# A change to a kernel

A Trainium2 kernel in raw Bass. Each change is traced through the code before it is run; then its result is given, and at the end why.

## The inputs

From the reference program:

~~~python
kernel_name = 'mk_conv_preact_d2_conv_nchw192_10dd82'
~~~

The reference program's inputs, by name, type and shape:

~~~text
x: float32 [4, 192, 64, 64]
L0_conv_gn_gamma: float32 [192]
L0_conv_gn_beta: float32 [192]
L0_conv_in_proj_w: float32 [768, 192]
L0_conv_conv1d_w: float32 [384, 4]
L0_conv_conv1d_b: float32 [384]
L0_conv_x_proj_w: float32 [44, 384]
L0_conv_dt_proj_w: float32 [384, 12]
L0_conv_dt_proj_b: float32 [384]
L0_conv_A_log: float32 [384, 16]
L0_conv_Dskip: float32 [384]
L0_conv_le_w: float32 [384, 1, 3, 3]
L0_conv_out_proj_w: float32 [192, 384]
L0_conv_proj_out_w: float32 [192, 192]
L1_conv_w_qkv: float32 [576, 192]
L1_conv_b_qkv: float32 [576]
L1_conv_w_dw: float32 [576, 1, 3, 3]
L1_conv_b_dw: float32 [576]
L1_conv_w_proj: float32 [192, 192]
L1_conv_b_proj: float32 [192]
L1_conv_temperature: float32 [4, 1, 1]
~~~

## The kernel

This version passes the check below. Parts that the changes do not touch are left out, as marked.

~~~python
from contextlib import ExitStack
import concourse.bass as bass
import numpy as np
from concourse import mybir
F32 = mybir.dt.float32
F16 = mybir.dt.float16
ALU = mybir.AluOpType
ACT = mybir.ActivationFunctionType
ds = bass.ds
C = 192
H = W = 64
L = H * W
# ... lines 13 to 15 left out
DB = DIN // 128
# ... lines 17 to 21 left out
BANK = 512
NCH = L // BANK
ROWS = BANK // W
TC = 1024
NTC = L // TC
# ... lines 27 to 42 left out
class Phase:
# ... lines 44 to 54 left out
    def ps(self, name, shape):
# ... lines 56 to 60 left out
def setup(nc, io, keep):
    with Phase(nc, "setup") as ph:
# ... lines 63 to 66 left out
        comb_ps = ph.ps("comb", [128, DB, BANK])
# ... lines 68 to 85 left out
        with nc.Block() as block:
# ... lines 87 to 103 left out
            def _(dve):
                dve.wait_ge(loaded, 16 * len(loads))
                dve.tensor_scalar(keep["le"][:, :, 4:5], keep["le"][:, :, 4:5], 1.0, None, ALU.add)
# ... lines 107 to 111 left out
                dve.tensor_scalar(tabs[:, :], tabs[:, :], -1.0, SHIFT_FREE, ALU.mult, ALU.add).then_inc(tmp, 1)
# ... lines 113 to 125 left out
class GroupNorm:
    EPS = 1e-5
    def __init__(self, ph, keep, x, ps, whole):
        self.keep, self.x, self.ps, self.whole = keep, x, ps, whole
# ... lines 130 to 144 left out
    def tensor(self, pe):
        pe.wait_ge(self.rows, 1)
        pe.matmul(self.ps[0:CB, 0:2 * NCB], self.keep["group_mean"][:, :],
                  self.chan[:, :, :].rearrange("p a b -> p (a b)"), start=True, stop=True).then_inc(self.means, 1)
        if self.whole:
            pe.wait_ge(self.rows, 2)
            for k in range(NCB):
                mm = pe.matmul(self.ps[0:CB, 0:2], self.keep["all_mean"][:, :], self.chan[:, :, k],
# ... lines 153 to 155 left out
        act.wait_ge(self.var, 1)
        act.activation(self.std[:, :], self.tmp[:, :], ACT.Sqrt).then_inc(self.root, 1)
        if self.whole:
            act.wait_ge(self.var, 2)
            act.activation(self.std[:, 0:1], self.tmp[:, 0:1], ACT.Sqrt).then_inc(self.root, 1)
    def vector(self, dve):
        step = Count(self.step)
        def then(ins):
            dve.wait_ge(self.step, step.on(ins))
        for k in range(NCB):
            for c in range(NCH):
                if self.x_in and c % (NCH // 2) == 0:
                    dve.wait_ge(self.x_in[2 * k + c // (NCH // 2)], 16)
                ins = dve.bn_stats(self.chunk_stats[:, k, c, :], self.x[:, k, c * BANK:(c + 1) * BANK])
        then(ins)
        for k in range(NCB):
            ins = dve.bn_aggr(self.mv[:, k, :], self.chunk_stats[:, k, :, :].rearrange("p c s -> p (c s)"))
        then(ins)
        mean, var = self.mv[:, :, 0], self.mv[:, :, 1]
        step.on(dve.tensor_copy(self.chan[:, 0, :], mean))
        then(dve.tensor_tensor(self.tmp[:, :], mean, mean, ALU.mult))
        dve.tensor_tensor(self.chan[:, 1, :], self.tmp[:, :], var, ALU.add).then_inc(self.rows, 1)
        dve.wait_ge(self.rows, 1)
        dve.wait_ge(self.means, 1)
        then(dve.tensor_copy(self.grp[:, :, :], self.ps[0:CB, 0:2 * NCB].rearrange("p (a b) -> p a b", a=2)))
        gm, gsq = self.grp[:, 0, :], self.grp[:, 1, :]
        then(dve.tensor_tensor(self.std[:, :], gm, gm, ALU.mult))
        dve.scalar_tensor_tensor(self.tmp[:, :], gsq, self.EPS, self.std[:, :], ALU.add, ALU.subtract).then_inc(self.var, 1)
        dve.wait_ge(self.var, 1)
        dve.wait_ge(self.root, 1)
        then(dve.reciprocal(self.scale[:, :], self.std[:, :]))
        then(dve.scalar_tensor_tensor(self.shift[:, :], gm, -1.0, self.scale[:, :], ALU.mult, ALU.mult))
        if not self.whole:
            return
        then(dve.tensor_tensor(self.tmp[:, :], mean, self.scale[:, :], ALU.mult))
        then(dve.tensor_tensor(self.chan[:, 0, :], self.tmp[:, :], self.shift[:, :], ALU.add))
        then(dve.tensor_tensor(self.tmp[:, :], self.chan[:, 0, :], self.chan[:, 0, :], ALU.mult))
        then(dve.tensor_tensor(self.chan[:, 1, :], self.scale[:, :], self.scale[:, :], ALU.mult))
        then(dve.tensor_tensor(self.chan[:, 1, :], self.chan[:, 1, :], var, ALU.mult))
        dve.tensor_tensor(self.chan[:, 1, :], self.chan[:, 1, :], self.tmp[:, :], ALU.add).then_inc(self.rows, 1)
        dve.wait_ge(self.rows, 2)
        dve.wait_ge(self.means, 2)
        then(dve.tensor_copy(self.tot[:, :], self.ps[0:CB, 0:2]))
        then(dve.tensor_tensor(self.std[:, 0:1], self.tot[:, 0:1], self.tot[:, 0:1], ALU.mult))
        dve.scalar_tensor_tensor(self.tmp[:, 0:1], self.tot[:, 1:2], self.EPS, self.std[:, 0:1],
                                 ALU.add, ALU.subtract).then_inc(self.var, 1)
        dve.wait_ge(self.var, 2)
        dve.wait_ge(self.root, 2)
        then(dve.reciprocal(self.std[:, 1:2], self.std[:, 0:1]))
        gamma, beta = self.keep["chan"][:, 0, :], self.keep["chan"][:, 1, :]
        r = self.std[:, 1:2]
        then(dve.scalar_tensor_tensor(self.scale[:, :], self.scale[:, :], r, gamma, ALU.mult, ALU.mult))
        then(dve.tensor_scalar(self.shift[:, :], self.shift[:, :], self.tot[:, 0:1], r, ALU.subtract, ALU.mult))
        then(dve.tensor_tensor(self.shift[:, :], self.shift[:, :], gamma, ALU.mult))
        then(dve.tensor_tensor(self.shift[:, :], self.shift[:, :], beta, ALU.add))
def layer0_project(nc, io, keep, dram, b):
    with Phase(nc, "l0pre") as ph:
        x = ph.sb("x", [CB, NCB, L])
        w_in = ph.sb("in_proj", [CB, NCB, 2 * DIN])
        u_raw = ph.sb("u_raw", [128, 2, L + 3])
        u_c = ph.sb("u_conv", [128, DB, L])
        z_s = ph.sb("z_silu", [128, 2, L])
        dbl = ph.sb("dbl", [DTR + 2 * NST, L])
        ps = ph.ps("ps", [128, 8, BANK])
        gn = GroupNorm(ph, keep, x, ps[:, 0, :], True)
        w_in_in, x_norm = ph.sem("w_in_loaded"), ph.sem("x_norm")
        tile_done, tile_read = ph.sem("tile_done"), ph.sem("tile_read")
        pads, conv, u_ready = ph.sem("pads"), ph.sem("conv"), ph.sem("u_ready")
        z_stored = [ph.sem("z_stored0"), ph.sem("z_stored1")]
        xp_done, dbl_ready = ph.sem("x_proj_done"), ph.sem("dbl_ready")
        dt_done, dt_read, dt_abs = ph.sem("dt_done"), ph.sem("dt_read"), ph.sem("dt_abs")
        e_ready, w_ready, ln_ready = ph.sem("e_ready"), ph.sem("w_ready"), ph.sem("ln_ready")
        tap_done, half_ready, rest_ready = ph.sem("tap_done"), ph.sem("half_ready"), ph.sem("rest_ready")
        delta_ready = ph.sem("delta_ready")
        delta_stored = [ph.sem(f"delta_stored{i}") for i in range(4)]
        u_stored, bc_stored = ph.sem("u_stored"), ph.sem("bc_stored")
        NT = 2 * DB * NCH
        NEARLY = (DB + 1) * NCH
        NQ = DB * NTC
        NSETS = 4
# ... lines 236 to 241 stand in the diff
                load_image(sp, x, io["x"][ds(b, 1)].rearrange("a (k p) l -> p (a k) l", p=CB), gn.x_in)
                sp.dma_start(w_in[:, :, :], io["in_proj_t"]).then_inc(w_in_in, 16)
                for m in range(DB):
                    sp.wait_ge(u_ready, m + 1)
                    sp.dma_start(dram["u"][m], u_c[:, m, :]).then_inc(u_stored, 16)
                sp.wait_ge(dbl_ready, NCH)
                sp.dma_start(dram["bc"], dbl[DTR:, :]).then_inc(bc_stored, 16)
                for q in range(NQ):
                    m, c = divmod(q, NTC)
                    sp.wait_ge(delta_ready, q + 1)
                    sp.dma_start(dram["delta"][m][:, c * TC:(c + 1) * TC], views[q % NSETS][2]
                                 ).then_inc(delta_stored[q % NSETS], 16)
                sp.wait_ge(u_stored, 16 * DB)
                sp.wait_ge(bc_stored, 16)
                sp.wait_ge(z_stored[0], 32)
                sp.wait_ge(z_stored[1], 16)
                for s in delta_stored:
                    sp.wait_ge(s, 16 * NQ // NSETS)
            @block.tensor
            def _(pe):
                gn.tensor(pe)
                pe.wait_ge(w_in_in, 16)
                pe.wait_ge(x_norm, NCB)
                def project(t):
                    m, c = divmod(t, NCH)
                    if t >= 4:
                        pe.wait_ge(tile_read, t - 3)
                    if t == NEARLY:
                        pe.wait_ge(dbl_ready, NCH)
                    for k in range(NCB):
                        mm = pe.matmul(ps[:, t % 4, :], w_in[:, k, m * 128:(m + 1) * 128],
                                       x[:, k, c * BANK:(c + 1) * BANK], start=(k == 0), stop=(k == NCB - 1))
                    mm.then_inc(tile_done, 1)
                for t in range(NEARLY):
                    project(t)
                pe.wait_ge(u_ready, DB)
                for c in range(NCH):
                    if c >= 4:
                        pe.wait_ge(dbl_ready, c - 3)
                    for k in range(DB):
                        mm = pe.matmul(ps[0:DTR + 2 * NST, 4 + c % 4, :], keep["x_proj"][:, k, :],
                                       u_c[:, k, c * BANK:(c + 1) * BANK], start=(k == 0), stop=(k == DB - 1))
                    mm.then_inc(xp_done, 1)
                pe.wait_ge(dbl_ready, NCH)
                for q in range(NQ):
# ... lines 287 to 292 stand in the diff
                                       dbl[0:DTR, col:col + BANK], start=True, stop=True)
                    mm.then_inc(dt_done, 1)
                    if q % 4 == 3:
                        for t in share(q // 4, NQ // 4, NT - NEARLY):
                            project(NEARLY + t)
            @block.scalar
            def _(act):
                gn.scalar(act)
                def unload_u(m):
                    if m == 0:
                        act.wait_ge(pads, 1)
                    if m >= 2:
                        act.wait_ge(conv, 2 * (m - 1))
                    for c in range(NCH):
                        t = m * NCH + c
                        act.wait_ge(tile_done, t + 1)
                        src = ps[:, t % 4, :].rearrange("p (r two w) -> p r two w", two=2, w=W)
                        dst = u_raw[:, m % 2, 3 + c * BANK:3 + (c + 1) * BANK].rearrange(
                            "p (r two w) -> p r two w", two=2, w=W)
                        act.activation(dst[:, :, 0, :], src[:, :, 0, :], ACT.Copy)
                        act.activation(dst[:, :, 1, :], src[:, :, 1, ::-1], ACT.Copy).then_inc(tile_read, 1)
                def silu_u(m):
                    act.wait_ge(conv, 2 * (m + 1))
                    act.activation(u_c[:, m, :], u_c[:, m, :], ACT.Silu, bias=conv_b[:, m:m + 1]).then_inc(u_ready, 1)
                def silu_z(t):
                    m, c = t // NCH - DB, t % NCH
                    if m >= 2 and c == 0:
                        act.wait_ge(z_stored[m % 2], 16)
                    act.wait_ge(tile_done, t + 1)
                    act.activation(z_s[:, m % 2, c * BANK:(c + 1) * BANK], ps[:, t % 4, :], ACT.Silu).then_inc(tile_read, 1)
                    if c == NCH - 1:
                        act.wait_ge(tile_read, t + 1)
                        act.dma_start(dram["z"][m], z_s[:, m % 2, :]).then_inc(z_stored[m % 2], 16)
                unload_u(0)
                unload_u(1)
                silu_u(0)
                unload_u(2)
                silu_u(1)
                for t in range(DB * NCH, NEARLY):
                    silu_z(t)
# ... lines 333 to 339 stand in the diff
                        act.wait_ge(delta_stored[q % NSETS], 16 * (q // NSETS))
# ... lines 341 to 347 stand in the diff
                    buf = views[q % NSETS]
                    act.wait_ge(w_ready, q + 1)
                    act.activation(buf[2], buf[1], ACT.Ln).then_inc(ln_ready, 1)
                for q in range(0, NQ + 2, 2):
                    if q < NQ:
                        softplus_front(q)
                        softplus_front(q + 1)
                    if q >= 2:
                        softplus_ln(q - 2)
                        softplus_ln(q - 1)
                    if q % 4 == 2 and q < NQ:
                        for t in share(q // 4, NQ // 4, NT - NEARLY):
                            silu_z(NEARLY + t)
            @block.vector
            def _(dve):
                dve.memset(u_raw[:, :, 0:3], 0.0).then_inc(pads, 1)
                gn.vector(dve)
                for k in range(NCB):
                    dve.tensor_scalar(x[:, k, :], x[:, k, :], gn.scale[:, k:k + 1], gn.shift[:, k:k + 1],
                                      ALU.mult, ALU.add).then_inc(x_norm, 1)
                tap = Count(tap_done)
                for m in range(DB):
                    order = [(k, half) for half in range(2) for k in range(4)]
                    last = {}
                    for k, half in order if m == 0 else sorted(order):
                        lo = half * L // 2
                        dst = u_c[:, m, lo:lo + L // 2]
                        src = u_raw[:, m % 2, lo + k:lo + k + L // 2]
                        w = conv_w[:, k, m:m + 1]
                        if k == 0:
                            dve.wait_ge(tile_read, NCH * m + NCH // 2 * (half + 1))
                            ins = dve.tensor_scalar(dst, src, w, None, ALU.mult)
                        else:
                            dve.wait_ge(tap_done, last[half])
                            ins = dve.scalar_tensor_tensor(dst, src, w, dst, ALU.mult, ALU.add)
                        if k < 3:
                            last[half] = tap.on(ins)
                        else:
                            ins.then_inc(conv, 1)
# ... lines 387 to 392 stand in the diff
                    dve.tensor_scalar(buf[1], buf[0], 1.0, None, ALU.add).then_inc(w_ready, 1)
                def correct(q):
                    buf = views[q % NSETS]
                    dve.wait_ge(w_ready, q + 1)
                    dve.scalar_tensor_tensor(buf[0], buf[1], -1.0, buf[0], ALU.add, ALU.subtract).then_inc(half_ready, 1)
                    dve.wait_ge(half_ready, q + 1)
                    dve.wait_ge(dt_read, q + 1)
                    dve.tensor_tensor(buf[3], buf[3], buf[0], ALU.subtract).then_inc(rest_ready, 1)
                def finish(q):
                    buf = views[q % NSETS]
                    dve.wait_ge(rest_ready, q + 1)
# ... lines 404 to 409 stand in the diff
                        finish(i)
                    for i in (q, q + 1) if q < NQ else ():
                        correct(i)
class Attention:
    def __init__(self, ph, keep, dram, b, units, s_bufs, o_bufs):
        self.keep, self.units, self.steps = keep, units, len(units) * KT
        self.s_bufs, self.o_bufs = s_bufs, o_bufs
        self.order = list(dict.fromkeys(h for h, _ in units))
        self.kv_bufs, self.q_bufs = min(2, len(self.order)), min(2, len(units))
        if not units:
            return
        pick = lambda name: dram[name][ds(b, 1)]
        self.dq = pick("q").rearrange("a s c l -> (a s) c l")
        self.dk = pick("k").rearrange("a s c l -> (a s) c l")
        self.dv = pick("v").rearrange("a h p t c -> (a h) p t c")
        self.do = pick("o").rearrange("a c l -> (a c) l")
        self.dden = pick("den").rearrange("a h l -> (a h) l")
        self.k = ph.sb("k", [2 * HD, self.kv_bufs, L], F16)
        self.v = ph.sb("v", [128, self.kv_bufs, KT, VROW])
        self.q = ph.sb("q", [2 * HD, self.q_bufs, 2, TC], F16)
        self.p = ph.sb("p", [128, 3, TC])
        self.o = ph.sb("o", [VROW + HD + 1, o_bufs, BANK])
        self.s_ps = ph.ps("s", [128, s_bufs, TC])
        self.o_ps = ph.ps("o", [128, o_bufs, BANK])
        self.loaded = [ph.sem(f"attn_in{i}") for i in range(2)]
        self.loads = [0, 0]
        self.ones, self.s_ready, self.p_ready = ph.sem("v_ones"), ph.sem("s_ready"), ph.sem("p_ready")
        self.pv_done, self.o_ready = ph.sem("pv_done"), ph.sem("o_ready")
        self.stored = [ph.sem(f"o_stored{i}") for i in range(o_bufs)]
    def unit(self, i):
        h, chunk = self.units[i]
        return slice(h * HD, (h + 1) * HD), chunk * TC, self.order.index(h) % self.kv_bufs, i % self.q_bufs
    def new_head(self, i):
        return i == 0 or self.units[i][0] != self.units[i - 1][0]
    def need(self, i):
        return sum(16 * (7 if self.new_head(j) else 4) for j in range(i % 2, i + 1, 2))
    def load(self, sp, i):
        rows, col, kv, qb = self.unit(i)
        sem = self.loaded[i % 2]
        if i >= 2:
            sp.wait_ge(self.pv_done, KT * (i - 1))
        for half in range(2):
            dst = slice(half * HD, (half + 1) * HD)
            if self.new_head(i):
                sp.dma_start(self.k[dst, kv, :], self.dk[half, rows, :]).then_inc(sem, 16)
            for part in range(2):
                sp.dma_start(self.q[dst, qb, part, :], self.dq[part, rows, ds(col, TC)]).then_inc(sem, 16)
        if self.new_head(i):
            sp.dma_start(self.v[:, kv, :, 0:HD], self.dv[self.units[i][0]]).then_inc(sem, 16)
    def store(self, sp, i):
        rows, col, _, _ = self.unit(i)
        h, buf = self.units[i][0], i % self.o_bufs
        sp.wait_ge(self.o_ready, i + 1)
        for half in range(2):
            sp.dma_start(self.do[rows, ds(col + half * BANK, BANK)],
                         self.o[half * VROW:half * VROW + HD, buf, :]).then_inc(self.stored[buf], 16)
            sp.dma_start(self.dden[h:h + 1, ds(col + half * BANK, BANK)],
                         self.o[half * VROW + HD:half * VROW + HD + 1, buf, :]).then_inc(self.stored[buf], 16)
    def end(self, sp):
        for buf in range(self.o_bufs if self.units else 0):
            sp.wait_ge(self.stored[buf], 64 * len(range(buf, len(self.units), self.o_bufs)))
    def ones_beside_v(self, pool):
        if self.units:
            pool.memset(self.v[:, :, :, HD + 1:], 0.0)
            pool.memset(self.v[:, :, :, HD:HD + 1], 1.0).then_inc(self.ones, 1)
    def scores(self, pe, g):
        i, t = divmod(g, KT)
        _, _, kv, qb = self.unit(i)
        if t == 0:
            pe.wait_ge(self.loaded[i % 2], self.need(i))
        if g >= self.s_bufs:
            pe.wait_ge(self.p_ready, g - self.s_bufs + 1)
        for half in range(2):
            cols = slice(half * BANK, (half + 1) * BANK)
            for part in range(2):
                mm = pe.matmul(self.s_ps[:, g % self.s_bufs, cols], self.k[:, kv, t * 128:(t + 1) * 128],
                               self.q[:, qb, part, cols], start=(part == 0), stop=(part == 1))
        mm.then_inc(self.s_ready, 1)
    def weigh(self, pe, g):
        i, t = divmod(g, KT)
# ... lines 490 to 506 left out
    def scalar(self, act, g):
# ... lines 508 to 511 left out
        act.activation(self.p[:, g % 3, :], self.s_ps[:, g % self.s_bufs, :], ACT.Exp,
                       bias=self.keep["temp"][:, 1, h:h + 1], scale=self.keep["temp"][:, 0, h:h + 1]
# ... lines 514 to 530 left out
def scan_alone(nc, keep, dram):
    with Phase(nc, "scan") as ph:
        NS = NST * DB
        ALL = NS * NTC
# ... lines 535 to 547 left out
        sums = ph.ps("y", [128, YS, TC])
# ... lines 549 to 574 left out
        with nc.Block(no_gpsimd_drain=True) as block:
            @block.sync
            def _(sp):
# ... lines 578 to 581 left out
                for a in range(1, NST * NTC):
# ... lines 583 to 587 left out
                    if n == R + 2 and j + 1 < NTC:
                        for m in range(DB):
                            load_chunk(sp, j + 1, m)
                for m in range(DB):
                    store_y(sp, (NTC - 1) * DB + m)
                for m in range(DB):
                    sp.wait_ge(y_stored[m], 16 * NTC)
# ... lines 595 to 613 left out
            def _(act):
                def decay(s):
                    j, n, m, _ = split(s)
                    if n == 0:
                        act.wait_ge(chunk_in[j % 2][m], 32 * (j // 2 + 1))
                    act.activation(da[:, s % R, :], delta[:, j % 2, m, :], ACT.Exp,
                                   scale=keep["a"][:, m, n:n + 1]).then_inc(da_ready, 1)
                for s in range(R):
                    decay(s)
                act.wait_ge(prepared, 1)
                for s in range(ALL):
# ... lines 625 to 628 left out
                    if s + R < ALL:
                        decay(s + R)
# ... lines 631 to 636 left out
            def _(dve):
# ... lines 638 to 651 left out
                def recur(s):
# ... lines 653 to 658 left out
                    dve.tensor_tensor_scan(h[:, s % R, :], da[:, s % R, :], dbu[:, s % R, :], carry[:, col:col + 1],
                                           ALU.mult, ALU.add).then_inc(h_ready, 1)
# ... lines 661 to 678 left out
def scan_and_attend(nc, keep, dram, b, scan, units):
    with Phase(nc, "mix") as ph:
        att = Attention(ph, keep, dram, b, units, *((2, 1) if scan else (3, 2)))
        NS = NST * DB
        ALL = NS * NTC
# ... lines 684 to 692 left out
        if scan:
# ... lines 694 to 699 left out
            h = ph.ps("h", [128, 3, BANK])
            carry = ph.sb("carry", [128, NS])
        swap_at = [min(NST * NTC * (2 * i + 1) // (2 * NU) + BCS, NST * NTC - 1) for i in range(NU)]
# ... lines 703 to 727 left out
        with nc.Block(no_gpsimd_drain=True) as block:
            @block.sync
            def _(sp):
# ... lines 731 to 735 left out
                if scan:
# ... lines 737 to 740 left out
                    for a in range(1, NST * NTC):
# ... lines 742 to 744 left out
                        if a % NST == 4 and a // NST + 1 < NTC:
# ... lines 746 to 749 left out
                    store_y(sp, NTC - 1)
# ... lines 751 to 755 left out
                if scan:
                    for i in range(2):
                        sp.wait_ge(y_stored[i], 16 * DB * len(range(i, NTC, 2)))
# ... lines 759 to 764 left out
            def _(act):
                def decay(s):
                    j, n, m, _ = split(s)
                    if n == 0:
                        act.wait_ge(chunk_in[j % 2][m], 32 * (j // 2 + 1))
                    if s >= 3:
                        act.wait_ge(h_ready, (s - 2) * PIECES)
                    act.activation(da[:, s % 3, :], delta[:, j % 2, m, :], ACT.Exp,
                                   scale=keep["a"][:, m, n:n + 1]).then_inc(da_ready, 1)
# ... lines 774 to 776 left out
                if scan:
                    for s in range(ahead):
                        decay(s)
                for g in range(NG):
                    if scan:
                        for s in share(g, NG, ALL - ahead):
                            decay(s + ahead)
# ... lines 784 to 787 left out
            def _(pool):
# ... lines 789 to 791 left out
                for q in range(ALL * PIECES):
# ... lines 793 to 799 left out
                    pool.tensor_tensor(y[:, j % 2, m, cols], y[:, j % 2, m, cols], hc[:, s % 3, cols],
                                       ALU.add).then_inc(y_done, 1)
            @block.vector
            def _(dve):
# ... lines 804 to 830 left out
                def recur(q):
# ... lines 832 to 837 left out
                    elif s >= NS:
                        dve.wait_ge(carried, q - NS * PIECES + PIECES)
                    dve.tensor_tensor_scan(h[:, q % 3, :], da[:, s % 3, cols], h[:, q % 3, :], carry[:, col:col + 1],
                                           ALU.mult, ALU.add).then_inc(h_ready, 1)
# ... lines 842 to 864 left out
def layer0_finish(nc, io, keep, dram, x, b, units):
    with Phase(nc, "l0post") as ph:
# ... lines 867 to 870 left out
        ps = ph.ps("ps", [128, 3, BANK])
# ... lines 872 to 878 left out
        NT = NTC * NCB * PER
# ... lines 880 to 884 left out
        with nc.Block(no_gpsimd_drain=True) as block:
            @block.sync
            def _(sp):
# ... lines 888 to 901 left out
                for quarter in range(NTC):
# ... lines 903 to 905 left out
                sp.wait_ge(stored, 16 * NTC)
# ... lines 907 to 914 left out
            def _(pe):
                for g in range(att.steps):
                    att.tensor(pe, g)
                for t in range(NT):
# ... lines 919 to 922 left out
                    for k in range(DB):
                        mm = pe.matmul(ps[0:CB, t % 3, :], keep["w_out"][:, k, mo * CB:(mo + 1) * CB],
# ... lines 925 to 933 left out
            def _(dve):
# ... lines 935 to 943 left out
                def convolve(places, between={}):
# ... lines 945 to 950 left out
                    for k in range(9):
                        for quarter, m in places:
# ... lines 953 to 958 left out
                            else:
                                dve.wait_ge(tap, last[quarter, m])
                                ins = dve.scalar_tensor_tensor(dst, src, w, dst, ALU.mult, ALU.add)
# ... lines 962 to 967 left out
                def residual(t):
                    _, mo, cols, _ = place(t)
                    dve.wait_ge(tile_done, t + 1)
                    dve.tensor_tensor(x[:, mo, cols], ps[0:CB, t % 3, :], x[:, mo, cols], ALU.add).then_inc(x1_ready, 1)
# ... lines 972 to 980 left out
                rest = [(quarter, m) for quarter in range(2, NTC) for m in range(DB)]
# ... lines 982 to 995 left out
def layer1_project(nc, io, keep, dram, x, b, units):
    with Phase(nc, "l1pre") as ph:
# ... lines 998 to 1011 left out
        ps = ph.ps("ps", [128, 2, BANK])
        ss_ps = ph.ps("ss", [128, BANK])
        gn = GroupNorm(ph, keep, x, ps[:, 0, :], False)
# ... lines 1015 to 1026 left out
        if units:
# ... lines 1028 to 1031 left out
            views = [[att.p[0:CB, i, :] for i in range(3)],
                     [v_flat[:, 0:NCB * BANK], v_flat[:, NCB * BANK:2 * NCB * BANK], fin_x[:, :]]]
            fin_o, fin_r, fin_x1 = ([views[i][k].rearrange("p (k l) -> p k l", k=NCB) for i in range(2)] for k in range(3))
# ... lines 1035 to 1071 left out
        with nc.Block(no_gpsimd_drain=True) as block:
# ... lines 1073 to 1117 left out
            def _(pe):
                def project(j, steps):
# ... lines 1120 to 1122 left out
                    for c in range(NCH):
# ... lines 1124 to 1126 left out
                        for k in range(NCB):
                            mm = pe.matmul(ps[0:CB, t % 2, :], w_qkv[:, k, j * CB:(j + 1) * CB],
# ... lines 1129 to 1132 left out
                def lengths(j):
# ... lines 1134 to 1136 left out
                    for c in range(NTC):
                        pe.wait_ge(sq_ready, j * NTC + c + 1)
# ... lines 1139 to 1147 left out
                def turn_v(j, g):
# ... lines 1149 to 1154 left out
                    for i in range(4):
                        col = (4 * g + i) * 128
                        mm = pe.transpose(ps[:, t % 2, i * CB:(i + 1) * CB], qkv[:, j % 2, col:col + 128],
                                          keep["ident"][0:CB, 0:CB])
                    mm.then_inc(tile_done, 1)
                def finish(i, mo):
# ... lines 1161 to 1163 left out
                    for k in range(NCB):
                        pe.matmul(ps[0:CB, t % 2, :], keep["w_proj"][:, k, mo * CB:(mo + 1) * CB], fin_o[i % 2][:, k, :],
                                  start=(k == 0), stop=False)
                    pe.matmul(ps[0:CB, t % 2, :], keep["ident"][0:CB, 0:CB], fin_x1[i % 2][:, mo, :],
                              start=False, stop=True).then_inc(tile_done, 1)
                for what, arg in plan():
# ... lines 1170 to 1172 left out
                    elif what == "norm":
                        gn.tensor(pe)
                    elif what == "project":
                        project(*arg)
                    elif what == "square":
# ... lines 1178 to 1183 left out
            def _(act):
                def unload(j, steps):
# ... lines 1186 to 1189 left out
                    for c in range(NCH):
                        t = j * NCH + c
                        act.wait_ge(tile_done, t + 1)
                        act.activation(pad[:, j % 2, 1 + c * ROWS:1 + (c + 1) * ROWS, 1:W + 1],
                                       ps[0:CB, t % 2, :].rearrange("p (r w) -> p r w", w=W), ACT.Identity,
                                       bias=b_qkv[:, j:j + 1]).then_inc(tile_read, 1)
# ... lines 1196 to 1204 left out
                def lengths(j):
                    act.wait_ge(conv, j + 1)
                    for c in range(NTC):
                        i = j * NTC + c
# ... lines 1209 to 1211 left out
                    act.wait_ge(ss_done, NTC * (j + 1))
# ... lines 1213 to 1220 left out
                for what, arg in plan():
# ... lines 1222 to 1224 left out
                    elif what == "norm":
                        gn.scalar(act)
                    elif what == "project":
                        unload(*arg)
                    elif what == "square":
# ... lines 1230 to 1232 left out
                def unload_v(j, g):
# ... lines 1234 to 1237 left out
                    act.activation(vt[:, :, 4 * g:4 * g + 4, :],
                                   ps[:, t % 2, 0:4 * CB].rearrange("p (i h c) -> p h i c", i=4, h=2),
# ... lines 1240 to 1245 left out
                def unload_piece(i, mo):
# ... lines 1247 to 1250 left out
                    act.activation(fin_out[:, i % 2, mo, :], ps[0:CB, t % 2, :], ACT.Identity,
                                   bias=b_proj[:, mo:mo + 1]).then_inc(tile_read, 1)
# ... lines 1253 to 1257 left out
            def _(dve):
                gn.vector(dve)
                for k in range(NCB):
                    dve.tensor_scalar(x[:, k, :], x[:, k, :], gn.scale[:, k:k + 1], gn.shift[:, k:k + 1],
                                      ALU.mult, ALU.add).then_inc(x_norm, 1)
                taps = Count(tap)
                def convolve(j):
                    order = [(k, half) for half in range(2) for k in range(9)]
                    last = {}
                    for k, half in order if j in (0, NB - 1) else sorted(order):
# ... lines 1268 to 1272 left out
                        if k == 0:
                            dve.wait_ge(tile_read, NCH * j + min(NCH, NCH // 2 * (half + 1) + 1))
                            ins = dve.tensor_scalar(dst, src, w, b_dw[:, j:j + 1], ALU.mult, ALU.add)
                        else:
                            dve.wait_ge(tap, last[half])
                            ins = dve.scalar_tensor_tensor(dst, src, w, dst, ALU.mult, ALU.add)
                        if k < 8:
                            last[half] = taps.on(ins)
                        elif half == 1:
# ... lines 1282 to 1321 left out
def layer1_finish(nc, io, keep, dram, b):
    with Phase(nc, "l1post") as ph:
# ... lines 1324 to 1327 left out
        ps = ph.ps("ps", [128, 8, BANK])
        den_in, den_inv, inv_stored = ph.sem("den_in"), ph.sem("den_inv"), ph.sem("inv_stored")
        o_in = [ph.sem(f"o_in{i}") for i in range(NTC)]
        r_in = [ph.sem(f"r_in{i}") for i in range(NTC)]
# ... lines 1332 to 1334 left out
        NT = NTC * NCB * PER
# ... lines 1336 to 1339 left out
        with nc.Block(no_gpsimd_drain=True) as block:
            @block.sync
            def _(sp):
                d = dram["den"][ds(b, 1)].rearrange("a h (t l) -> (a h t) l", l=128)
                sp.dma_start(den[:, :], d).then_inc(den_in, 16)
                for i in range(NTC):
# ... lines 1346 to 1351 left out
                for i in range(NTC):
# ... lines 1353 to 1355 left out
                sp.wait_ge(stored, 16 * NTC)
            @block.scalar
            def _(act):
# ... lines 1359 to 1361 left out
                for i in range(NTC):
# ... lines 1363 to 1368 left out
            def _(pe):
                for t in range(NT):
# ... lines 1371 to 1374 left out
                    for k in range(NCB):
                        mm = pe.matmul(ps[0:CB, t % 8, :], keep["w_proj"][:, k, mo * CB:(mo + 1) * CB],
# ... lines 1377 to 1379 left out
            def _(dve):
# ... lines 1381 to 1388 left out
                for i in range(NTC):
                    if i + 1 < NTC:
                        scale(i + 1)
                    for t in range(NCB * PER * i, NCB * PER * (i + 1)):
                        mo, cols = place(t)
                        dve.wait_ge(tile_done, t + 1)
                        dve.scalar_tensor_tensor(x[:, mo, cols], ps[0:CB, t % 8, :], b_proj[:, mo:mo + 1], x[:, mo, cols],
                                                 ALU.add, ALU.add).then_inc(ready, 1)
def build(nc, io):
# ... lines 1398 to 1411 left out
    with ExitStack() as ctx:
        keep = {k: ctx.enter_context(nc.sbuf_tensor(f"keep_{k}", shape, F32)) for k, shape in kept.items()}
        setup(nc, io, keep)
        everything = [(h, chunk) for h in range(HEADS) for chunk in range(NTC)]
# ... lines 1416 to 1474 left out
~~~

## The check

Each version is built for the chip and then run in the instruction-level simulator with its race detector on. The run must end, and the outputs must be finite and agree with the reference within bounds. A version can fail by a data race, a semaphore race, a deadlock, NaN or inf, wrong values, a read of memory that it has not written, or a refusal by the build. The simulator fills memory that was never written with NaN and refuses most reads of bytes that still belong to an earlier tile.

## Change 1, to the kernel above

~~~diff
--- before.py
+++ after.py
@@ -236,6 +236,8 @@
         views = [[t[:, r, i * TC:(i + 1) * TC] for i in range(4)] for t in (u_raw, u_c) for r in range(2)]
         conv_b, dt_b = keep["inner"][:, 0, :], keep["inner"][:, 1, :]
         conv_w = keep["inner"][:, 3:7, :]
+        def dt_result(q):
+            return ps[:, 4 + 2 * (q % 2):6 + 2 * (q % 2), :].rearrange("p a b -> p (a b)")
         with nc.Block() as block:
             @block.sync
             def _(sp):
@@ -287,6 +289,7 @@
                     m, chunk = divmod(q, NTC)
                     if q >= 2:
                         pe.wait_ge(dt_read, q - 1)
+                        pe.wait_ge(dt_abs, q - 1)
                     for c in range(2):
                         col = chunk * TC + c * BANK
                         mm = pe.matmul(ps[:, 4 + 2 * (q % 2) + c, :], keep["dt_proj"][:, m, :],
@@ -333,7 +336,7 @@
                 silu_u(2)
                 def softplus_front(q):
                     m, buf = q // NTC, views[q % NSETS]
-                    v = ps[:, 4 + 2 * (q % 2):6 + 2 * (q % 2), :].rearrange("p a b -> p (a b)")
+                    v = dt_result(q)
                     act.wait_ge(dt_done, q + 1)
                     if q >= NSETS:
                         act.wait_ge(delta_ready, q - NSETS + 1)
@@ -341,7 +344,6 @@
                     elif q == 2:
                         act.wait_ge(u_stored, 16 * DB)
                     act.activation(buf[0], v, ACT.Abs, bias=dt_b[:, m:m + 1]).then_inc(dt_abs, 1)
-                    act.activation(buf[3], v, ACT.Relu, bias=dt_b[:, m:m + 1]).then_inc(dt_read, 1)
                     act.wait_ge(dt_abs, q + 1)
                     act.activation(buf[0], buf[0], ACT.Exp, scale=-1.0).then_inc(e_ready, 1)
                 def softplus_ln(q):
@@ -387,6 +389,15 @@
                 for c in range(NCH):
                     dve.wait_ge(xp_done, c + 1)
                     dve.tensor_copy(dbl[:, c * BANK:(c + 1) * BANK], ps[0:DTR + 2 * NST, 4 + c % 4, :]).then_inc(dbl_ready, 1)
+                def positive(q):
+                    m = q // NTC
+                    dve.wait_ge(dt_done, q + 1)
+                    if q >= NSETS:
+                        dve.wait_ge(delta_ready, q - NSETS + 1)
+                    elif q == 2:
+                        dve.wait_ge(u_stored, 16 * DB)
+                    dve.tensor_scalar(views[q % NSETS][3], dt_result(q), dt_b[:, m:m + 1], 0.0, ALU.add, ALU.max
+                                      ).then_inc(dt_read, 1)
                 def add_one(q):
                     buf = views[q % NSETS]
                     dve.wait_ge(e_ready, q + 1)
@@ -404,6 +415,8 @@
                     dve.wait_ge(ln_ready, q + 1)
                     dve.tensor_tensor(buf[2], buf[2], buf[3], ALU.add).then_inc(delta_ready, 1)
                 for q in range(0, NQ + 2, 2):
+                    for i in (q, q + 1) if q < NQ else ():
+                        positive(i)
                     for i in (q, q + 1) if q < NQ else ():
                         add_one(i)
                     for i in (q - 2, q - 1) if q >= 2 else ():
~~~

### Trace

1. Hunks in order.
   - Hunk 1 adds `dt_result(q)`, a view of PSUM `ps` banks 4,5 (q even) or 6,7 (q odd), 1024 fp32 wide.
   - Hunk 2 adds `pe.wait_ge(dt_abs, q - 1)` beside the `dt_read` wait.
   - Hunk 3 makes the scalar engine take `v` from `dt_result(q)`.
   - Hunk 4 removes the scalar `Relu` into `buf[3]`, which incremented `dt_read`.
   - Hunk 5 adds `positive(q)` on the vector engine: waits on `dt_done`, then `delta_ready` or `u_stored`, one `tensor_scalar` from PSUM into `views[q % NSETS][3]`, `dt_read` +1.
   - Hunk 6 calls `positive(q)`, `positive(q + 1)` ahead of `add_one`.

2. Names and sizes. L = 4096, BANK = 512, NCH = 8, TC = 1024, NTC = 4. NT and the passing `z_stored` waits (32 and 16, three stores over two rows) give DB = 3, so NQ = 12, NT = 48, NEARLY = 32. `dt_result(1)` is `ps[:, 6:8, :]`, inside the eight banks. The old expression for `v` is identical, so hunks 1 and 3 change no address. No memory is added.

3. Arithmetic and operands. The removed line computed relu(v + b). The new one computes max(v + `dt_b[:, m:m + 1]`, 0.0), with m = q // NTC as before. q = 5 gives m = 1 in both. The input is fp32 PSUM, the output fp32 SBUF, with one pointer scalar and one immediate. The vector engine may read PSUM, with one tensor input there, and the output is 128 partitions by 1024, matching the input. Values and legality close.

4. Does `buf[3]` get overwritten too early? `views` puts sets 0 and 1 in `u_raw` rows 0 and 1, sets 2 and 3 in `u_c` rows 0 and 1. `positive(0)` writes `u_raw[:, 0, 3072:4096]`. Its last readers are the m = 2 convolution taps. `dt_done >= 1` needs `dbl_ready` 8, which needs `xp_done`, which needs `u_ready` 3, which needs `conv` 6. The same chain orders the taps of row 1 before `positive(1)`.
   `positive(2)` writes `u_c[:, 0, 3072:4096]`. The x_proj matmuls that read it are finished by `xp_done` 8, and `dve.wait_ge(u_stored, 16 * DB)` waits for all three stores, 48. `positive(3)` follows that wait in the same stream. This closes.

5. Reuse of a set at q = 4. `positive(4)` waits for `delta_ready >= 1`, the completion of `finish(0)`, the last reader of set 0's `buf[3]`. q = 11 waits for 8, which is `finish(7)`. Outgoing DMAs read `views[...][2]`, not `[3]`, so the missing `delta_stored` wait in `positive` leaves no DMA hazard. In `correct(q)`, `dve.wait_ge(dt_read, q + 1)` covers the read of the freshly written `buf[3]` on the vector engine itself; by the Trainium skill's vector page its DRAIN is no read-after-write fence.

6. Can the vector engine wait for its own future increment? Iteration q = 4 waits for `delta_ready` 1 then 2. Iteration q = 2 already issued `finish(0)` and `finish(1)`. Iteration 10 waits for 7 and 8, and iteration 8 issued `finish(6)` and `finish(7)`. No self-lock. Iteration 12 issues only finishes.

7. Can PE, scalar and vector form a cycle? PE at q = 4 needs `dt_read` 3 and `dt_abs` 3, from `positive(2)` and Abs(2). After q = 3 it also projects a share of the 16 late tiles, needing `tile_read` from `silu_z`. The scalar engine reaches those after front(2), front(3), ln(0) and ln(1). The ln steps need `w_ready` 1 and 2, issued in vector iteration 0. Vector iteration 4 may sit at `dt_done` 5 meanwhile, and nothing in the scalar path to the tiles needs vector iteration 4. front(4) needs `delta_ready` 1 from iteration 2. The same order repeats for q = 7 and 8. At the end, `dt_done` 12 needs `dt_read` 10 and `dt_abs` 10, both from earlier steps. No deadlock.

8. PSUM write against reads. For q = 2 PE overwrites banks 4,5, last read by Abs(0) and `positive(0)`. It waits `dt_abs >= 1` and `dt_read >= 1`. For q = 11 it waits for 10 of each, hence index 9, same parity. Each semaphore has one incrementing engine and one increment per q, so each threshold identifies its access. The write side closes, and no semaphore race appears.

9. Are the two readers ordered with each other? On the scalar engine the printed waits before Abs are `act.wait_ge(dt_done, q + 1)` and buffer waits; the access is `act.activation(buf[0], v, ACT.Abs, ...)`. On the vector engine: `dve.wait_ge(dt_done, q + 1)`, then `dve.tensor_scalar(..., dt_result(q), ...)`. At q = 0 both are released by `dt_done` reaching 1, and both stream banks 4 and 5 on all 128 partitions from column 0. Abs increments `dt_abs`, for which `positive` does not wait. `positive` increments `dt_read`, for which Abs does not wait. Before the change Abs and Relu shared the scalar queue, so only one engine ever read these banks.
   Two reads do not disturb values in an ordinary memory, so does the overlap matter? The Trainium skill's PSUM page says yes: ScalarE and VectorE on one bank and quadrant at the same time raise `PSUM_COLLISION`, reads against reads included, and colliding readers mostly get wrong data.

10. Could some indirect edge separate them? At q = 0 the vector engine finished its `dbl` copies before `dt_done` 1, since PE waited for `dbl_ready` 8. The scalar engine's earlier work is at latest the early z tiles in banks 0 to 3. If it lags there, Abs(0) may start late, but by chance only. At q = 1 Abs(1) follows Exp(0) while `positive(1)` follows `positive(0)`, again unordered. At q = 4 both wait on `delta_ready` and `dt_done` 5, released together. Twelve pairs are unordered, and several are likely to overlap in time, each access streaming 1024 elements.

11. Other vector neighbours. `add_one(q)` waits for `e_ready` and reads `buf[0]`, disjoint from `buf[3]`. `finish` and `correct` keep their waits. The scalar Exp still waits for `dt_abs`. These close.

12. Weighing. Buffers, counts, arithmetic and progress hold. The remaining fault is the unordered pair of Abs and `positive` on banks 4,5 and 6,7, a bank conflict between two engines first possible at q = 0. The one doubt is whether the checker treats read against read as a conflict. The forecast is a failure as a PSUM bank conflict, reported as a data race.

Verdict before the run: it fails with a data race (chance of passing: 36 in 100).

### Result

The version failed with a data race.

~~~text
PsumBankConflict: PSUM bank conflict (core 0): Activation READ(l0pre127_ps_ps) and the earlier DVE READ(l0pre127_ps_ps) both use PSUM bank 4, partitions 0-31, and nothing orders them: the earlier instruction is DVE instruction #84 and engine Activation is only synchronized with DVE instructions through #83.
Prior Instruction I-771 : DVE TensorScalarPtr wait:S[l0pre127_dt_done]>=1 out=[dt.float32@l0pre127_u_raw_set+3072:[[8198, 128], [1, 1024]]] in=[dt.float32@l0pre127_ps_ps_set+2048:[[4096, 128], [1, 1024]], dt.float32@keep_inner_set+3:[[21, 128], [1, 1]], 0] op0=AluOpType.add reverse0=False op1=AluOpType.max reverse1=False apply_transpose=False is_tensor_scalar_addr=False is_scalar_tensor_tensor=False is_tensor_tensor_scan=False negate_second_output=False  update:S[l0pre127_dt_read]++1
Current Instruction I-505 : ACT Activation wait:S[l0pre127_dt_done]>=1 out=[dt.float32@l0pre127_u_raw_set:[[8198, 128], [1, 1024]]] in=[dt.float32@l0pre127_ps_ps_set+2048:[[4096, 128], [1, 1024]], dt.float32@keep_inner_set+3:[[21, 128], [1, 1]], 1, 0] func=ActivationFunctionType.Abs  update:S[l0pre127_dt_abs]++1
~~~

## Trying a fix

Step 9 already found this fault: Activation I-505, `Abs` waiting for `l0pre127_dt_done` >= 1, and DVE I-771, the `tensor_scalar` of `positive(0)` under the same wait, both read bank 4. The repair must order each pair; a `dt_abs` wait in `positive` does so for all twelve.

~~~diff
--- before.py
+++ after.py
@@ -393,4 +393,5 @@
                     m = q // NTC
                     dve.wait_ge(dt_done, q + 1)
+                    dve.wait_ge(dt_abs, q + 1)
                     if q >= NSETS:
                         dve.wait_ge(delta_ready, q - NSETS + 1)
~~~

`positive(q)` now starts only after `Abs(q)` has completed. `Abs(q + 2)` on the same banks already follows `positive(q)` through `dt_read`, PE and `dt_done`. The new risk is a cycle: `Abs(4)` needs `delta_ready` 1 from vector iteration 2 and the late z tiles, neither of which needs vector iteration 4. Each later `dt_abs` increment follows the scalar engine's own wait for the earlier one, so the count is safe. A hidden second fault looks unlikely. Chance of passing: 93 in 100.

The patched version passed the check.

The run confirms that `dve.wait_ge(dt_abs, q + 1)` orders each pair of reads, with no deadlock or semaphore race; the patched version was not run on a chip. The patch cures the fault and keeps the `Relu` work on VectorE. From q = 4, `positive(q)` also inherits Abs's `delta_stored` wait, which its own buffer does not need. No other place needs mending.

## Why change 1 failed

The Trainium skill's PSUM page decides the case: ScalarE and VectorE may not use one bank and quadrant together, reads included, so two reads need an order of their own. Before change 1, Abs and Relu shared the scalar queue, so no second engine read the dt results. On a chip, a start on one semaphore value makes overlap likely, and with it `PSUM_COLLISION` and mostly wrong data.

The trace in hindsight. Step 9 decided it, with the right engines, banks and semaphore value.

Part of step 9 is false: "only one engine ever read these banks". VectorE already read banks 4 to 7 through `dve.tensor_copy(dbl[:, c * BANK:(c + 1) * BANK], ps[0:DTR + 2 * NST, 4 + c % 4, :])`, ordered before the dt matmuls by `dbl_ready`.

Step 10 is false in "at latest the early z tiles in banks 0 to 3". `silu_u(2)` follows those tiles, and `dt_done` 1 depends on its `u_ready` 3, so ScalarE cannot lag there. Its "released together" at q = 4 is also unsupported: Abs(4) waits in addition for `act.wait_ge(delta_stored[q % NSETS], 16 * (q // NSETS))`, which `positive(4)` did not in the failing version, though that wait does not order the two reads. The twelve unordered pairs recount correctly.

The result settles step 12's doubt: the checker does count read against read. The patched version keeps `positive`'s buffer waits, though its wait on `dt_abs` now implies them, because Abs makes the same waits first. It makes `pe.wait_ge(dt_abs, q - 1)` redundant too: `dt_read` at q - 1 implies that Abs(q - 2) has finished.

To carry over. When one of two reads of the same PSUM bank and quadrant moves to another engine, check that the two reads are ordered; a shared wait on the matmul orders each after the write but not against the other.
